# A change to a kernel

A Trainium2 kernel in raw Bass. Each change is traced through the code before it is run; then its result is given, and at the end why.

## The inputs

From the reference program:

~~~python
kernel_name = 'mk_decoder_preln_d1_seqx_r8_ea71b9'
~~~

The reference program's inputs, by name, type and shape:

~~~text
x: float32 [16, 128, 256]
fside_S2_0: float32 [128]
ctx_2048: float32 [16, 128, 256]
L0_attn_Wq: float32 [256, 256]
L0_attn_bq: float32 [256]
L0_attn_Wk: float32 [256, 256]
L0_attn_bk: float32 [256]
L0_attn_Wv: float32 [256, 256]
L0_attn_bv: float32 [256]
L0_attn_Wo: float32 [256, 256]
L0_attn_bo: float32 [256]
L0_xattn_k: float32 [16, 256]
L0_ffn_gate_w: float32 [16, 256]
L0_ffn_expert_gate_up: float32 [16, 352, 256]
L0_ffn_expert_down: float32 [16, 256, 176]
L0_ffn_shared_gate_up: float32 [1408, 256]
L0_ffn_shared_down: float32 [256, 704]
L0_ffn_shared_gate_vec: float32 [1, 256]
~~~

## The kernel

This version passes the check below. Parts that the changes do not touch are left out, as marked.

~~~python
from contextlib import ExitStack
import numpy as np
import concourse.bass as bass
from concourse import mybir
ALU = mybir.AluOpType
ACT = mybir.ActivationFunctionType
F32 = mybir.dt.float32
F16 = mybir.dt.float16
BF16 = mybir.dt.bfloat16
X = mybir.AxisListType.X
P = 128
E = 256
KC = E // P
HEADS, HD = 16, 16
GROUPS, SIDE = 16, 8
# ... lines 16 to 25 stand in the diff
AW = R0 + 20
GU = KC * 2 * CHUNK
STAGE = GU + DT * E
class Row:
    def __init__(self, b, half, par):
        self.b, self.half, self.par = b, half, par
def numbered(b):
    return Row(b, b // 2, b % 2)
class Signal:
    def __init__(self, sem, per):
        self.sem, self.per = sem, per
    def value(self, row, k=None, back=0):
        k = self.per if k is None else k
        return row.b * self.per + (k - back * self.per)
    def wait(self, eng, row, k=None, back=0):
        if isinstance(row.b, int) and row.b < back:
            return
        eng.wait_ge(self.sem, self.value(row, k, back))
def build(nc, x, ctx_in, w_attn, w_moe, toep, bias_qk, bias_v, bias_o, skip,
          trig, causal, ident, halves, out):
    NB = x.shape[0]
    stack = ExitStack()
    with stack:
# ... lines 49 to 52 left out
        def signal(name, per=1):
            return Signal(sem(name), per)
        wa = [sb(f"w_attn_{n}", [P, KC, AW], F16) for n in ("hi", "lo")]
# ... lines 56 to 67 left out
        id_sb = sb("identity", [P, P])
# ... lines 69 to 77 left out
        xn = [sb(f"x_norm{n}", [P, E]) for n in range(3)]
        minus_half = sb("minus_half", [P, 1])
        tT = [sb(f"lhs_t_{n}", [P, KC, P], F16) for n in ("hi", "lo")]
        qkb = sb("qk_biased", [P, 8, P])
        qk = sb("qk_cos_then_roped", [P, 2, 2, P])
        rs = sb("rope_sin", [P, 2, 2, P])
        kmask = sb("k_by_parity", [P, 2, KC, P])
        v_f = sb("v_biased", [P, HEADS, HD])
# ... lines 86 to 100 left out
        sks = sb("skip_sum", [P, KC, GROUPS])
        skc = sb("skip_out", [P, KC, P])
        late = iter(np.cumsum([0, E, E, CHUNK, CHUNK, DPAD, DPAD]).tolist())
        def take(n, dt=F32):
            at = next(late)
# ... lines 106 to 109 left out
        lg = sb("logits", [P, EXPERTS + 8 - TOP])
# ... lines 111 to 114 left out
        ex = sb("router_exp", [P, EXPERTS])
        gth = sb("gate_tanh", [P, 1])
        esel = sb("router_sel", [P, EXPERTS])
        esum = sb("router_sum", [P, 1])
        erec = sb("router_recip", [P, 1])
        cw = [sb(f"expert_weight{i}", [P, NR]) for i in range(2)]
        th = take(CHUNK)
        ga = take(CHUNK)
        hh = take(DPAD)
# ... lines 124 to 127 left out
        pg, pu, ph, pacc = bank("ps_gate"), bank("ps_up"), bank("ps_inner_t"), bank("ps_out")
        pf = stack.enter_context(nc.psum_tensor("ps_front", [P, 4, 512], F32))
# ... lines 130 to 148 left out
        lhs_lo = signal("lhs_lo", 2)
# ... lines 150 to 171 left out
        x1_ready = signal("x1_ready")
# ... lines 173 to 185 left out
        x2_ready = signal("x2_ready")
        xn3_T = signal("xn3_transposed")
        xT_hi = signal("moe_x_hi")
        xT_lo = signal("moe_x_lo")
# ... lines 190 to 196 stand in the diff
        cw_ready = signal("expert_weight_ready", 2)
        NC = NCHUNK
        gate_ready = signal("gate_ready", NC)
        up_ready = signal("up_ready", NC)
        tanh_done = signal("tanh_done", NC)
        gate_done = signal("gate_done", NC)
        inner_done = signal("inner_done", NC)
        inner_T = signal("inner_transposed", NC)
        inner_hi = signal("inner_hi", NC)
        inner_lo = signal("inner_lo", NC)
        down_done = signal("down_done", NC)
        y_ready = signal("y_ready")
        ring = lambda g: pf[:, g, :]
# ... lines 210 to 250 stand in the diff
            eng.wait_ge(s_const, NCONST)
            for (semaphore, _), value in zip(waits, values):
                eng.wait_ge(semaphore, value)
        none = lambda *a: None
        block = stack.enter_context(nc.Block())
        @block.sync
        def _(sp):
            def load_x(row):
                if not (isinstance(row.b, int) and row.b < 2):
                    wait_apart(sp, (normed[0].sem, normed[0].value(row, back=2)),
                               (xb_ready.sem, xb_ready.value(row, back=2)))
                sp.dma_start(x_sb[row.par][:], x[row.b]).then_inc(s_x[row.par], 16)
            def load_ctx(row):
                if not (isinstance(row.b, int) and row.b < 2):
                    wait_apart(sp, (vc_T.sem, vc_T.value(row, back=2)))
                sp.dma_start(c_sb[row.par][:], ctx_in[row.b]).then_inc(s_c[row.par], 16)
            def store_row(row):
                wait_apart(sp, (y_ready.sem, y_ready.value(row)))
                sp.dma_start(out[row.b], x2[row.par][:]).then_inc(s_y[row.par], 16)
# ... lines 270 to 292 left out
            with sp.Fori(0, (NB - 6) // 2) as i:
# ... lines 294 to 296 left out
                store_row(Row(2 * i + 3, i + 1, 1))
                load_x(Row(2 * i + 7, i + 3, 1))
                load_ctx(Row(2 * i + 6, i + 3, 0))
            store_row(numbered(NB - 4))
            load_ctx(numbered(NB - 1))
            for r in range(NB - 3, NB):
                store_row(numbered(r))
            for par in range(2):
                sp.wait_ge(s_y[par], 16 * (NB // 2))
        @block.tensor
# ... lines 307 to 325 stand in the diff
            def project_v(pe, row):
# ... lines 327 to 333 stand in the diff
                def piece(pe, row):
                    if half == 0:
                        roped.wait(pe, row)
                        k_masked.wait(pe, row)
                        qk_biased.wait(pe, row)
                        v_done.wait(pe, row)
                    else:
                        exped.wait(pe, row, 2)
                    for bank in (2, 3):
                        nc.tensor.matmul(ring(bank).rearrange("p (s n) -> p s n", n=P), id_b[:], causal_b[:].rearrange("p (a n) -> p a n", a=1).broadcast_to([P, 4, P]),
                                         start=True, stop=False, skip_group_check=True)
                    for c in range(KC):
                        for e in range(2):
                            for g in range(2 * half, 2 * half + 2):
                                rows = slice(32 * g, 32 * g + 32)
                                s = 2 * c + e
                                last = nc.tensor.matmul(ring(2 + g % 2)[:, s * P:(s + 1) * P], qk[rows, 0, c, :],
                                                        kmask[rows, e, c, :], start=False, stop=True,
                                                        skip_group_check=True)
                    last.then_inc(scored.sem, 1)
                return piece
            def t_probs(g):
                def piece(pe, row):
                    exped.wait(pe, row, g + 1)
                    if g < 2:
                        exped.wait(pe, row, g + 3)
                    else:
                        pT_lo.wait(pe, row, g - 1)
                    for s in range(4):
                        last = nc.tensor.transpose(ring(2 + g % 2)[:, s * P:(s + 1) * P], sm[:, g, s, :], id_sb[:])
                    last.then_inc(probs_T.sem, 1)
                return piece
            def attend(pe, row):
# ... lines 367 to 376 left out
            def t_attn(pe, row):
# ... lines 378 to 381 left out
            def out_proj(pe, row):
                lhs_hi.wait(pe, row, 2)
                lhs_lo.wait(pe, row, 2)
                for kc in range(KC):
                    for a, b, first, end in products(kc == 0, kc == KC - 1):
                        last = nc.tensor.matmul(ring(2)[:, 0:E], tT[a][:, kc, :], wa[b][:, kc, O0:O0 + E],
                                                start=first, stop=end)
                last.then_inc(wo_ready.sem, 1)
            def t_vc(pe, row):
# ... lines 391 to 397 stand in the diff
                        last = nc.tensor.transpose(ring(0)[:, at:at + P], src[:, c * P:(c + 1) * P], id_sb[:])
                last.then_inc(vc_T.sem, 1)
            def conv(half):
                def piece(pe, row):
                    kv_hi.wait(pe, row, half + 1)
                    kv_lo.wait(pe, row, half + 1)
                    if half == 0:
                        vc_ready.wait(pe, row)
                        xT_lo.wait(pe, row, back=1)
                        if isinstance(row.b, int) and row.b == 0:
# ... lines 408 to 421 left out
            def t_conv(pe, row):
# ... lines 423 to 427 left out
            def t_norm3(pe, row):
# ... lines 429 to 432 left out
            def router(pe, row):
# ... lines 434 to 443 left out
                last.then_inc(routed.sem, 1)
# ... lines 445 to 450 left out
            def gate(pe, row, c):
# ... lines 452 to 461 left out
            def up(pe, row, c):
                if c == 0:
                    inner_done.wait(pe, row, back=1)
                else:
                    inner_done.wait(pe, row, c)
                half_product(pu, 1, pe, row, c, up_ready)
            def turn(pe, row, c):
                inner_done.wait(pe, row, c + 1)
                if c == 0:
                    pe.wait_ge(s_pad, 1)
                    inner_lo.wait(pe, row, back=1)
                else:
                    inner_lo.wait(pe, row, c)
                for t in range(DT):
                    last = nc.tensor.transpose(ph[:, t * P:(t + 1) * P], hh[:, t * P:(t + 1) * P], id_sb[:])
                last.then_inc(inner_T.sem, 1)
            def down(pe, row, c):
                inner_hi.wait(pe, row, c + 1)
                inner_lo.wait(pe, row, c + 1)
                if c == 0:
                    y_ready.wait(pe, row, back=1)
                for t in range(DT):
                    for a, b, first, end in products(c == 0 and t == 0, c == NC - 1 and t == DT - 1):
                        last = nc.tensor.matmul(pacc[:, 0:E], hT[a][:, t, :], wd[b][:, c, t, :],
                                                start=first, stop=end)
                last.then_inc(down_done.sem, 1)
# ... lines 488 to 498 stand in the diff
            def lhs_split(n):
                def piece(act, row):
                    (xn_T, o_T)[n].wait(act, row)
                    if n == 0:
# ... lines 503 to 509 stand in the diff
                def piece(act, row):
                    (q_ready, k_ready)[side].wait(act, row)
                    cos_done.wait(act, row, back=1)
# ... lines 513 to 519 stand in the diff
            def split_v(act, row):
                v_done.wait(act, row)
                av_ready.wait(act, row, back=1)
                nc.scalar.activation(v_sb[0][:, :, 0:HD], v_f[:], ACT.Copy).then_inc(v_hi.sem, 1)
            def exp_probs(g):
                def piece(act, row):
                    maxed.wait(act, row, g + 1)
                    probs_T.wait(act, row, g + 1, back=1)
                    for s in range(4):
                        last = nc.scalar.activation(sm[:, g, s, :], ring(2 + g % 2)[:, s * P:(s + 1) * P],
                                                    ACT.Exp, bias=mx[:, g, s:s + 1])
                    last.then_inc(exped.sem, 1)
                return piece
            def copy_probs(g):
                def piece(act, row):
                    probs_T.wait(act, row, g + 1)
                    av_ready.wait(act, row, back=1)
                    nc.scalar.activation(pT[0][:, g, :, :].rearrange("p s n -> p (s n)"), ring(2 + g % 2),
                                         ACT.Copy).then_inc(pT_hi.sem, 1)
                return piece
            def split_kv(half):
                def piece(act, row):
                    kv_ready.wait(act, row, half + 1)
                    conv_ready.wait(act, row, half + 1, back=1)
                    groups = slice(8 * half, 8 * half + 8)
                    nc.scalar.activation(kvh[0][:, :, groups, :], kv[:, :, groups, :], ACT.Copy)\
                        .then_inc(kv_hi.sem, 1)
                return piece
            def copy_vc(act, row):
# ... lines 549 to 552 left out
                nc.scalar.activation(vcT[:].rearrange("p a c n -> p (a c n)"), ring(0),
                                     ACT.Copy).then_inc(vc_ready.sem, 1)
            def moe_x_hi(act, row):
                xn3_T.wait(act, row)
                if not (isinstance(row.b, int) and row.b < 2):
# ... lines 558 to 570 stand in the diff
                    act.wait_ge(s_w_lo, 2 * NC)
                if c == 0:
                    gate_done.wait(act, row, back=1)
                else:
                    gate_done.wait(act, row, c)
                nc.scalar.activation(th[:], pg[:, 0:CHUNK], ACT.Tanh, scale=0.5 / WS).then_inc(tanh_done.sem, 1)
            def turn(act, row, c):
                inner_T.wait(act, row, c + 1)
                if c == 0:
                    down_done.wait(act, row, back=1)
                else:
                    down_done.wait(act, row, c)
                nc.scalar.activation(hT[0][:].rearrange("p t n -> p (t n)"), ph[:, 0:DPAD],
                                     ACT.Copy).then_inc(inner_hi.sem, 1)
            act.wait_ge(s_const, NCONST)
            act.wait_ge(s_wa, 16)
            nc.scalar.activation(wa[0][:].rearrange("p k n -> p (k n)"), stage_a, ACT.Copy,
                                 scale=WS).then_inc(s_wa_hi, 1)
            def split_toeplitz(act):
                act.wait_ge(s_toep, 16)
                nc.scalar.activation(toep_w[0][:].rearrange("p g c n -> p (g c n)"), scratch[:], ACT.Copy,
                                     scale=WS).then_inc(s_t_hi, 1)
            def prepare(act, c):
                if c == 0:
                    split_toeplitz(act)
                act.wait_ge(s_stage[c % 2], 16 * (c // 2 + 1))
                nc.scalar.activation(wgu[0][:, c].rearrange("p k s n -> p (k s n)"), stage[c % 2][:, 0:GU],
# ... lines 598 to 609 stand in the diff
            def norm(n, src_of, ready, used):
                def stats(dve, row):
                    ready(dve, row)
                    nc.vector.bn_stats(st6[n][:], src_of(row)).then_inc(ln_step[n].sem, 1)
# ... lines 614 to 616 left out
                    nc.vector.tensor_scalar(var[n][:], mv[n][:, 1:2], EPS, None, ALU.add)\
                        .then_inc(ln_step[n].sem, 1)
                def result(dve, row):
                    rstd_ready[n].wait(dve, row)
                    used.wait(dve, row, back=1)
                    nc.vector.tensor_scalar(xn[n][:], src_of(row), mv[n][:, 0:1], rstd[n][:],
                                            ALU.subtract, ALU.mult).then_inc(normed[n].sem, 1)
                return stats, result
            norm1 = norm(0, lambda row: x_sb[row.par][:],
                         lambda dve, row: dve.wait_ge(s_x[row.par], row.half * 16 + 16), xn_T)
            norm2 = norm(1, lambda row: x1[:], lambda dve, row: x1_ready.wait(dve, row), vc_T)
            norm3 = norm(2, lambda row: x2[row.par][:], lambda dve, row: x2_ready.wait(dve, row), xn3_T)
# ... lines 629 to 642 stand in the diff
                v_hi.wait(dve, row)
                nc.vector.tensor_tensor(v_sb[1][:, :, 0:HD], v_f[:], v_sb[0][:, :, 0:HD], ALU.subtract)\
                    .then_inc(v_lo.sem, 1)
            def split_probs(g):
                def piece(dve, row):
                    pT_hi.wait(dve, row, g + 1)
                    nc.vector.tensor_tensor(pT[1][:, g, :, :].rearrange("p s n -> p (s n)"), ring(2 + g % 2),
                                            pT[0][:, g, :, :].rearrange("p s n -> p (s n)"), ALU.subtract)\
                        .then_inc(pT_lo.sem, 1)
                return piece
            def rope(side):
                def piece(dve, row):
                    qk_biased.wait(dve, row, side + 1)
                    scored.wait(dve, row, back=1)
                    cos = trig_sb[:, side, 0:1, :].broadcast_to([P, 2, P])
                    nc.vector.tensor_tensor(qk[:, side], qkb[:, 4 * side:4 * side + 2, :], cos, ALU.mult)\
                        .then_inc(cos_done.sem, 1)
                    cos_done.wait(dve, row, side + 1)
                    sin_done.wait(dve, row, side + 1)
                    nc.vector.tensor_tensor(qk[:, side], qk[:, side], rs[:, side], ALU.add).then_inc(roped.sem, 1)
                return piece
            def mask_keys(dve, row):
# ... lines 665 to 669 left out
            def row_max(g):
                def piece(dve, row):
                    scored.wait(dve, row, g // 2 + 1)
                    nc.vector.tensor_reduce(mx[:, g, :], ring(2 + g % 2).rearrange("p (s n) -> p s n", n=P), X,
                                            ALU.max, negate=True).then_inc(maxed.sem, 1)
                return piece
            def normalise(dve, row):
# ... lines 677 to 682 left out
                nc.vector.tensor_tensor(o_sb[:].rearrange("p (h d) -> p h d", d=HD), o[:, :, 0:HD],
                                        rsum[:].rearrange("p (h a) -> p h a", a=1).broadcast_to([P, HEADS, HD]),
                                        ALU.mult).then_inc(o_ready.sem, 1)
            def residual1(dve, row):
# ... lines 687 to 689 left out
                nc.vector.scalar_tensor_tensor(out=x1[:], in0=ring(2)[:, 0:E], scalar=1.0 / WS, in1=xb[:],
                                               op0=ALU.mult, op1=ALU.add).then_inc(x1_ready.sem, 1)
            def skip_sum(dve, row):
                sk_mul.wait(dve, row)
                sk_out.wait(dve, row, back=1)
                nc.vector.tensor_reduce(sks[:].rearrange("p c g -> p (c g)"),
                                        sk2[:].rearrange("p c (g i) -> p (c g) i", i=SIDE),
                                        X, ALU.add).then_inc(sk_sum.sem, 1)
            def gate_conv(half, c):
                def piece(dve, row):
# ... lines 700 to 714 left out
                    nc.vector.tensor_reduce(o2[:, c, half * 64:half * 64 + 64],
                                            z[:, k % 2 * 512:k % 2 * 512 + 512].rearrange("p (n i) -> p n i", i=SIDE),
                                            X, ALU.add).then_inc(gsum.sem, 1)
                return piece
            def residual2(dve, row):
                o2_T.wait(dve, row)
                if not (isinstance(row.b, int) and row.b < 2):
                    dve.wait_ge(s_y[row.par], row.half * 16)
                nc.vector.scalar_tensor_tensor(out=x2[row.par][:], in0=ring(0)[:, 0:E], scalar=1.0 / WS, in1=x1[:],
                                               op0=ALU.mult, op1=ALU.add).then_inc(x2_ready.sem, 1)
            def moe_x_lo(dve, row):
                xT_hi.wait(dve, row)
                nc.vector.tensor_tensor(xT[row.par][1][:].rearrange("p c n -> p (c n)"), ring(1)[:, 0:E],
                                        xT[row.par][0][:].rearrange("p c n -> p (c n)"), ALU.subtract)\
                    .then_inc(xT_lo.sem, 1)
            def logits(dve, row):
                routed.wait(dve, row)
# ... lines 732 to 743 stand in the diff
                    .then_inc(pick_done.sem, 1)
                pick_done.wait(dve, row, 2)
                ex_ready.wait(dve, row)
                nc.vector.scalar_tensor_tensor(out=esel[:], in0=picked[:, 0:EXPERTS], scalar=-NEG, in1=ex[:],
                                               op0=ALU.is_equal, op1=ALU.mult).then_inc(sel_done.sem, 1)
                sel_done.wait(dve, row, 1)
                nc.vector.reduce_sum(esum[:], esel[:], X).then_inc(sel_done.sem, 1)
# ... lines 751 to 761 stand in the diff
                if c == 0:
                    inner_done.wait(dve, row, back=1)
                else:
                    inner_done.wait(dve, row, c)
                nc.vector.scalar_tensor_tensor(out=ga[:], in0=th[:], scalar=1.0, in1=pg[:, 0:CHUNK],
                                               op0=ALU.add, op1=ALU.mult).then_inc(gate_done.sem, 1)
            def turn(dve, row, c):
                inner_hi.wait(dve, row, c + 1)
                nc.vector.tensor_tensor(hT[1][:].rearrange("p t n -> p (t n)"), ph[:, 0:DPAD],
                                        hT[0][:].rearrange("p t n -> p (t n)"), ALU.subtract)\
                    .then_inc(inner_lo.sem, 1)
            def up(dve, row, c):
                gate_done.wait(dve, row, c + 1)
# ... lines 775 to 788 stand in the diff
                        out=hh[:, 0:CHUNK], in0=pu[:, 0:CHUNK], scalar=cw[row.par][:, EXPERTS:NR],
                        in1=ga[:], op0=ALU.mult, op1=ALU.mult)
                last.then_inc(inner_done.sem, 1)
            def finish(dve, row):
                down_done.wait(dve, row)
                nc.vector.scalar_tensor_tensor(out=x2[row.par][:], in0=pacc[:, 0:E], scalar=1.0 / WS,
                                               in1=x2[row.par][:], op0=ALU.mult, op1=ALU.add)\
                    .then_inc(y_ready.sem, 1)
            nc.vector.memset(v_sb[0][:, :, HD:HD + 1], 1.0).then_inc(s_once, 1)
            nc.vector.memset(v_sb[1][:, :, HD:HD + 1], 0.0).then_inc(s_once, 1)
            nc.vector.memset(lg[:, EXPERTS:], NEG).then_inc(s_once, 1)
# ... lines 800 to 802 left out
            nc.vector.tensor_copy(id_b[:], id_sb[:]).then_inc(s_once, 1)
            nc.vector.tensor_copy(causal_b[:], causal_sb[:]).then_inc(s_once, 1)
            nc.vector.tensor_scalar(skip64[:], skip_sb[:], WS, None, ALU.mult).then_inc(s_once, 1)
# ... lines 806 to 809 left out
            def split_toeplitz(dve):
                dve.wait_ge(s_t_hi, 1)
                nc.vector.scalar_tensor_tensor(out=toep_w[1][:].rearrange("p g c n -> p (g c n)"), in0=scratch[:],
                                               scalar=WS, in1=toep_w[0][:].rearrange("p g c n -> p (g c n)"),
                                               op0=ALU.mult, op1=ALU.subtract).then_inc(s_t_lo, 1)
            def prepare(dve, c):
                if c == 0:
                    split_toeplitz(dve)
                for n, (w, at, rearr) in enumerate(((wgu, slice(0, GU), "p k s n -> p (k s n)"),
                                                    (wd, slice(GU, STAGE), "p t n -> p (t n)"))):
                    dve.wait_ge(s_w_hi, 2 * c + n + 1)
                    nc.vector.scalar_tensor_tensor(out=w[1][:, c].rearrange(rearr), in0=stage[c % 2][:, at],
                                                   scalar=WS, in1=w[0][:, c].rearrange(rearr), op0=ALU.mult,
                                                   op1=ALU.subtract).then_inc(s_w_lo, 1)
# ... lines 824 to 839 stand in the diff
            def add_bias(pool, row):
                pool.wait_ge(s_x[row.par], row.half * 16 + 16)
                x1_ready.wait(pool, row, back=1)
                nc.gpsimd.tensor_tensor(xb[:], x_sb[row.par][:], bo_sb[:], ALU.add).then_inc(xb_ready.sem, 1)
            def rope_sin(side):
                def piece(pool, row):
                    qk_biased.wait(pool, row, side + 1)
                    roped.wait(pool, row, side + 1, back=1)
                    sin = trig_sb[:, side, 1:2, :].broadcast_to([P, 2, P])
                    nc.gpsimd.tensor_tensor(rs[:, side], qkb[:, 4 * side + 2:4 * side + 4, :], sin, ALU.mult)\
                        .then_inc(sin_done.sem, 1)
                return piece
            def products_kv(half):
                def piece(pool, row):
                    vc_ready.wait(pool, row)
                    if isinstance(row.b, int) and row.b == 0:
                        pool.wait_ge(s_t_hi, 1)
                        pool.wait_ge(s_t_lo, 1)
                    G2 = GROUPS // 2
                    cols = slice(half * 64, half * 64 + 64)
                    for c in range(KC):
                        vT = vcT[:, 0, c, cols].rearrange("p (h a i) -> p h a i", a=1, i=SIDE)
                        cT = vcT[:, 1, c, cols].rearrange("p (h j a) -> p h j a", a=1, j=SIDE)
                        last = nc.gpsimd.tensor_tensor(
                            kv[:, c, half * G2:(half + 1) * G2, :].rearrange("p h (j i) -> p h j i", i=SIDE),
                            cT.broadcast_to([P, G2, SIDE, SIDE]), vT.broadcast_to([P, G2, SIDE, SIDE]), ALU.mult)
                    last.then_inc(kv_ready.sem, 1)
                return piece
            def split_kv(half):
                def piece(pool, row):
                    kv_hi.wait(pool, row, half + 1)
                    groups = slice(8 * half, 8 * half + 8)
                    nc.gpsimd.tensor_tensor(kvh[1][:, :, groups, :], kv[:, :, groups, :], kvh[0][:, :, groups, :],
                                            ALU.subtract).then_inc(kv_lo.sem, 1)
                return piece
            def skip_products(pool, row):
                sk_sum.wait(pool, row, back=1)
                nc.gpsimd.tensor_tensor(sk1[:], vcT[:, 0], vcT[:, 1], ALU.mult).then_inc(sk_mul.sem, 1)
                sk_mul.wait(pool, row, 1)
                nc.gpsimd.tensor_tensor(sk2[:], sk1[:],
                                        skip64[:].rearrange("p (a n) -> p a n", a=1).broadcast_to([P, KC, P]),
                                        ALU.mult).then_inc(sk_mul.sem, 1)
            def skip_out(pool, row):
                sk_sum.wait(pool, row)
                o2_ready.wait(pool, row, back=1)
                nc.gpsimd.tensor_tensor(skc[:].rearrange("p c (g j) -> p (c g) j", j=SIDE),
                                        vcT[:, 1].rearrange("p c (g j) -> p (c g) j", j=SIDE),
                                        sks[:].rearrange("p c (g a) -> p (c g) a", a=1)
                                        .broadcast_to([P, KC * GROUPS, SIDE]), ALU.mult).then_inc(sk_out.sem, 1)
            def conv_out(pool, row):
# ... lines 890 to 892 left out
                nc.gpsimd.tensor_tensor(o2f[:], o2[:], skc[:], ALU.add).then_inc(o2_ready.sem, 1)
            def root(n):
                def piece(pool, row):
                    ln_step[n].wait(pool, row)
                    nc.gpsimd.tensor_tensor(rstd[n][:], var[n][:], minus_half[:], ALU.pow)\
                        .then_inc(rstd_ready[n].sem, 1)
                return piece
            nc.gpsimd.memset(minus_half[:], -0.5).then_inc(s_half, 1)
            pool.wait_ge(s_half, 1)
# ... lines 902 to 912 stand in the diff
    exps = -np.arange(0, HD, 2, dtype=np.float32) / np.float32(HD)
    thetas = np.repeat(np.power(np.float32(10000.0), exps), 2)
    angles = (pos * thetas[None, :]).astype(np.float32)
    sign = np.where(np.arange(HD) % 2 == 0, -1.0, 1.0)
    cos = np.cos(angles).T
    sin = np.sin(angles).T * sign[:, None]
    both = np.stack([np.tile(cos, (P // HD, 1)), np.tile(sin, (P // HD, 1))], axis=1).astype(np.float32)
    return np.stack([both * np.float32(HD ** -0.5), both], axis=1)
def constants():
    at = np.arange(P)
    return {
        "trig": rope_tables(),
        "causal": np.where(at[None, :] > at[:, None], NEG, 0.0).astype(np.float32),
        "ident": np.eye(P, dtype=np.float32),
        "halves": np.stack([(at // HD) % 2 == 0, (at // HD) % 2 == 1], axis=1).astype(np.float32),
    }
def by_rows(w):
    return w.reshape(KC, P, -1).transpose(1, 0, 2)
def attention_weights(Wq, Wk, Wv, Wo, gate_w, gate_vec):
    swap = np.arange(E) ^ 1
    pad = np.zeros((E, AW - R0 - NR), np.float32)
# ... lines 934 to 942 stand in the diff
    dn[:, :CHUNK] = downs.reshape(NCHUNK, CHUNK, E)
    dn = dn.reshape(NCHUNK, DT, P, E).transpose(0, 2, 1, 3).reshape(NCHUNK, P, DT * E)
    return np.concatenate([gu, dn], axis=2)
def toeplitz(k):
    padded = np.concatenate([np.zeros((GROUPS, P - 1), np.float32), k], axis=1)
    at = P - 1 + np.arange(2 * P)[None, :] - np.arange(P)[:, None]
    return padded[:, at].transpose(1, 0, 2).reshape(P, GROUPS, 2, P)
def bias_columns(bq, bk):
    swap = np.arange(E) ^ 1
    return np.stack([b.reshape(KC, P)[c] for b in (bq, bq[swap], bk, bk[swap]) for c in range(KC)], axis=1)
# ... lines 953 to 976 left out
~~~

## The check

Each version is built for the chip and then run in the instruction-level simulator with its race detector on. The run must end, and the outputs must be finite and agree with the reference within bounds. A version can fail by a data race, a semaphore race, a deadlock, NaN or inf, wrong values, a read of memory that it has not written, or a refusal by the build. The simulator fills memory that was never written with NaN and refuses most reads of bytes that still belong to an earlier tile.

## Change 1, to the kernel above

~~~diff
--- before.py
+++ after.py
@@ -16,10 +16,11 @@
 EXPERTS, TOP, INTER, SHARED = 16, 4, 176, 704
 CHUNK = 2 * INTER
 NCHUNK = (EXPERTS * INTER + SHARED) // CHUNK
-NSPARSE = EXPERTS * INTER // CHUNK
+NSHARED = SHARED // CHUNK
 DT = 3
 DPAD = DT * P
 WS = 64.0
+SILU = 0.5 / (WS * WS)
 EPS = 1e-5
 NEG = -1e30
 QK, V0, O0, R0, NR = 8 * P, 8 * P, 8 * P + E, 8 * P + 2 * E, EXPERTS + 1
@@ -190,7 +191,8 @@
         routed = signal("router_logits")
         lg_ready = signal("logits_ready")
         lmax_ready = signal("logit_max_ready")
-        ex_ready = signal("router_exp_ready", 2)
+        gth_ready = signal("shared_gate_tanh_ready")
+        ex_ready = signal("router_exp_ready")
         top_ready = signal("top8_ready")
         pick_done = signal("pick_done", 2)
         sel_done = signal("select_done", 3)
@@ -210,41 +212,46 @@
         def products(first, last):
             terms = ((0, 0), (0, 1), (1, 0))
             return [(a, b, first and n == 0, last and n == 2) for n, (a, b) in enumerate(terms)]
-        ATT, MIX = 0, 1
-        def step(eng, att, mix, moe, pieces, gate, turn, up, down, finish, fill=None):
-            rows = (att, mix)
+        ATT, MIX, MOE = 0, 1, 2
+        def step(eng, att, mix, moe, prev, pieces, gate, turn, up, down, finish, fill=None):
+            rows = (att, mix, moe)
             def run(at):
                 for which, piece in pieces.get(at, ()):
                     if rows[which] is not None:
                         piece(eng, rows[which])
             for c in range(NC):
+                before = (moe, c - 1) if c > 0 else (prev, NC - 1)
+                if before[0] is not None:
+                    turn(eng, *before)
                 if moe is not None:
-                    if c > 0:
-                        turn(eng, moe, c - 1)
                     gate(eng, moe, c)
                     up(eng, moe, c)
                 if fill is not None:
                     fill(c)
                 run(2 * c)
-                if moe is not None and c > 0:
-                    down(eng, moe, c - 1)
+                if before[0] is not None:
+                    down(eng, *before)
+                    if c == 0:
+                        finish(eng, prev)
                 run(2 * c + 1)
-            if moe is not None:
-                turn(eng, moe, NC - 1)
-                down(eng, moe, NC - 1)
-                finish(eng, moe)
         def steps(eng, *fns, prepare=None):
             def fill(first):
                 return prepare and (lambda c: prepare(eng, first + c // 2) if c % 2 else None)
-            step(eng, numbered(0), None, None, *fns, fill=fill(0))
-            step(eng, numbered(1), numbered(0), None, *fns, fill=fill(NC // 2))
-            step(eng, numbered(2), numbered(1), numbered(0), *fns)
-            step(eng, numbered(3), numbered(2), numbered(1), *fns)
+            step(eng, numbered(0), None, None, None, *fns, fill=fill(0))
+            step(eng, numbered(1), numbered(0), None, None, *fns, fill=fill(NC // 2))
+            step(eng, numbered(2), numbered(1), numbered(0), None, *fns)
+            step(eng, numbered(3), numbered(2), numbered(1), numbered(0), *fns)
             with eng.Fori(0, (NB - 4) // 2) as i:
-                step(eng, Row(2 * i + 4, i + 2, 0), Row(2 * i + 3, i + 1, 1), Row(2 * i + 2, i + 1, 0), *fns)
-                step(eng, Row(2 * i + 5, i + 2, 1), Row(2 * i + 4, i + 2, 0), Row(2 * i + 3, i + 1, 1), *fns)
-            step(eng, None, numbered(NB - 1), numbered(NB - 2), *fns)
-            step(eng, None, None, numbered(NB - 1), *fns)
+                step(eng, Row(2 * i + 4, i + 2, 0), Row(2 * i + 3, i + 1, 1), Row(2 * i + 2, i + 1, 0),
+                     Row(2 * i + 1, i, 1), *fns)
+                step(eng, Row(2 * i + 5, i + 2, 1), Row(2 * i + 4, i + 2, 0), Row(2 * i + 3, i + 1, 1),
+                     Row(2 * i + 2, i + 1, 0), *fns)
+            step(eng, None, numbered(NB - 1), numbered(NB - 2), numbered(NB - 3), *fns)
+            step(eng, None, None, numbered(NB - 1), numbered(NB - 2), *fns)
+            turn, down, finish = fns[2], fns[4], fns[5]
+            turn(eng, numbered(NB - 1), NC - 1)
+            down(eng, numbered(NB - 1), NC - 1)
+            finish(eng, numbered(NB - 1))
         NCONST = 16 * 8
         def wait_apart(eng, *waits):
             values = [v if isinstance(v, int) else eng.to_reg(v) for _, v in waits]
@@ -307,19 +314,20 @@
         def _(pe):
             def t_norm(pe, row):
                 normed[0].wait(pe, row)
-                x1_ready.wait(pe, row, back=1)
+                lhs_lo.wait(pe, row, back=1)
                 for c in range(KC):
-                    last = nc.tensor.transpose(ring(2)[:, c * P:(c + 1) * P], xn[0][:, c * P:(c + 1) * P], id_sb[:])
+                    last = nc.tensor.transpose(ring(3)[:, c * P:(c + 1) * P], xn[0][:, c * P:(c + 1) * P], id_sb[:])
                 last.then_inc(xn_T.sem, 1)
             def project_qk(pe, row):
                 lhs_hi.wait(pe, row, 1)
                 lhs_lo.wait(pe, row, 1)
+                x1_ready.wait(pe, row, back=1)
                 for side, ready in ((0, q_ready), (1, k_ready)):
                     for t in range(4):
                         col = (4 * side + t) * P
                         for kc in range(KC):
                             for a, b, first, end in products(kc == 0, kc == KC - 1):
-                                last = nc.tensor.matmul(ring(3 - side)[:, t * P:(t + 1) * P],
+                                last = nc.tensor.matmul(ring(2 + side)[:, t * P:(t + 1) * P],
                                                         wa[a][:, kc, col:col + P], tT[b][:, kc, :],
                                                         start=first, stop=end)
                     last.then_inc(ready.sem, 1)
@@ -327,7 +335,7 @@
                 qk_biased.wait(pe, row, 1)
                 for kc in range(KC):
                     for a, b, first, end in products(kc == 0, kc == KC - 1):
-                        last = nc.tensor.matmul(ring(3)[:, 0:E], tT[a][:, kc, :], wa[b][:, kc, V0:V0 + E],
+                        last = nc.tensor.matmul(ring(2)[:, 0:E], tT[a][:, kc, :], wa[b][:, kc, V0:V0 + E],
                                                 start=first, stop=end)
                 last.then_inc(v_ready.sem, 1)
             def scores(half):
@@ -391,7 +399,7 @@
                 normed[1].wait(pe, row)
                 pe.wait_ge(s_c[row.par], row.half * 16 + 16)
                 lg_ready.wait(pe, row, back=1)
-                ex_ready.wait(pe, row, back=1)
+                gth_ready.wait(pe, row, back=1)
                 for n, src in ((0, xn[1]), (1, c_sb[row.par])):
                     for c in range(KC):
                         at = (2 * n + c) * P
@@ -488,11 +496,12 @@
             pe.wait_ge(s_const, NCONST)
             pe.wait_ge(s_wa_lo, 1)
             pe.wait_ge(s_once, 7)
-            pieces = {2: [(ATT, t_norm), (MIX, t_vc)], 4: [(ATT, project_qk)], 5: [(ATT, project_v)],
-                      6: [(MIX, conv(0))], 7: [(ATT, scores(0))], 9: [(MIX, conv(1))], 10: [(ATT, scores(1))],
-                      12: [(ATT, t_probs(0)), (ATT, t_probs(1))], 13: [(MIX, t_conv)],
-                      14: [(ATT, t_probs(2)), (ATT, t_probs(3))], 15: [(MIX, t_norm3)],
-                      16: [(ATT, attend)], 17: [(ATT, t_attn), (MIX, router)], 19: [(ATT, out_proj)]}
+            pieces = {0: [(MIX, out_proj)], 2: [(ATT, t_norm)], 4: [(MIX, t_vc), (ATT, project_qk)],
+                      6: [(ATT, project_v)], 8: [(ATT, scores(0))], 10: [(MIX, conv(0))],
+                      12: [(ATT, scores(1))], 13: [(MIX, conv(1))],
+                      14: [(ATT, t_probs(0)), (ATT, t_probs(1))],
+                      16: [(MIX, t_conv)], 17: [(ATT, t_probs(2)), (ATT, t_probs(3))],
+                      18: [(MIX, t_norm3), (ATT, attend)], 19: [(MIX, router), (ATT, t_attn)]}
             steps(pe, pieces, gate, turn, up, down, none)
         @block.scalar
         def _(act):
@@ -503,7 +512,7 @@
                         wo_ready.wait(act, row, back=1)
                     else:
                         v_ready.wait(act, row)
-                    nc.scalar.activation(tT[0][:].rearrange("p c n -> p (c n)"), ring(2 + n)[:, 0:E],
+                    nc.scalar.activation(tT[0][:].rearrange("p c n -> p (c n)"), ring(3)[:, 0:E],
                                          ACT.Copy).then_inc(lhs_hi.sem, 1)
                 return piece
             def biased(side):
@@ -513,7 +522,7 @@
                     sin_done.wait(act, row, back=1)
                     for t in range(4):
                         n = 4 * side + t
-                        last = nc.scalar.activation(qkb[:, n, :], ring(3 - side)[:, t * P:(t + 1) * P],
+                        last = nc.scalar.activation(qkb[:, n, :], ring(2 + side)[:, t * P:(t + 1) * P],
                                                     ACT.Identity, bias=bqk_sb[:, n:n + 1], scale=1.0 / WS)
                     last.then_inc(qk_biased.sem, 1)
                 return piece
@@ -558,13 +567,15 @@
                     up_ready.wait(act, row, back=2)
                 nc.scalar.activation(xT[row.par][0][:].rearrange("p c n -> p (c n)"), ring(1)[:, 0:E],
                                      ACT.Copy).then_inc(xT_hi.sem, 1)
+            def gate_tanh(act, row):
+                routed.wait(act, row)
+                cw_ready.wait(act, row, 1, back=1)
+                nc.scalar.activation(gth[:], ring(0)[:, EXPERTS:NR], ACT.Tanh, scale=0.5 / WS)\
+                    .then_inc(gth_ready.sem, 1)
             def router_exp(act, row):
                 lmax_ready.wait(act, row)
                 sel_done.wait(act, row, back=1)
-                cw_ready.wait(act, row, back=1)
                 nc.scalar.activation(ex[:], lg[:, 0:EXPERTS], ACT.Exp, bias=lmax[:]).then_inc(ex_ready.sem, 1)
-                nc.scalar.activation(gth[:], ring(0)[:, EXPERTS:NR], ACT.Tanh, scale=0.5 / WS)\
-                    .then_inc(ex_ready.sem, 1)
             def gate(act, row, c):
                 gate_ready.wait(act, row, c + 1)
                 if isinstance(row.b, int) and row.b == 0 and c == 0:
@@ -598,12 +609,14 @@
                                      ACT.Copy, scale=WS).then_inc(s_w_hi, 1)
                 nc.scalar.activation(wd[0][:, c].rearrange("p t n -> p (t n)"), stage[c % 2][:, GU:STAGE],
                                      ACT.Copy, scale=WS).then_inc(s_w_hi, 1)
-            pieces = {2: [(ATT, lhs_split(0)), (MIX, copy_vc)], 4: [(ATT, biased(0)), (ATT, biased(1))],
-                      5: [(MIX, split_kv(0))], 6: [(ATT, split_v)], 7: [(ATT, exp_probs(0)), (ATT, exp_probs(1))],
-                      8: [(MIX, split_kv(1))], 10: [(ATT, exp_probs(2)), (ATT, exp_probs(3))],
-                      12: [(ATT, copy_probs(0)), (ATT, copy_probs(1))],
-                      14: [(ATT, copy_probs(2)), (ATT, copy_probs(3))], 15: [(MIX, moe_x_hi)],
-                      17: [(ATT, lhs_split(1)), (MIX, router_exp)]}
+            pieces = {0: [(MOE, router_exp)], 2: [(ATT, lhs_split(0))],
+                      4: [(MIX, copy_vc), (ATT, biased(0)), (ATT, biased(1))],
+                      6: [(MIX, split_kv(0))], 8: [(ATT, split_v), (MIX, split_kv(1))],
+                      10: [(ATT, exp_probs(0)), (ATT, exp_probs(1))],
+                      13: [(ATT, exp_probs(2)), (ATT, exp_probs(3))],
+                      14: [(ATT, copy_probs(0)), (ATT, copy_probs(1))],
+                      17: [(ATT, copy_probs(2)), (ATT, copy_probs(3))],
+                      18: [(MIX, moe_x_hi)], 19: [(MIX, gate_tanh), (ATT, lhs_split(1))]}
             steps(act, pieces, gate, turn, none, none, none, prepare=prepare)
         @block.vector
         def _(dve):
@@ -629,14 +642,14 @@
             def lhs_split(n):
                 def piece(dve, row):
                     lhs_hi.wait(dve, row, n + 1)
-                    nc.vector.tensor_tensor(tT[1][:].rearrange("p c n -> p (c n)"), ring(2 + n)[:, 0:E],
+                    nc.vector.tensor_tensor(tT[1][:].rearrange("p c n -> p (c n)"), ring(3)[:, 0:E],
                                             tT[0][:].rearrange("p c n -> p (c n)"), ALU.subtract)\
                         .then_inc(lhs_lo.sem, 1)
                 return piece
             def v_bias(dve, row):
                 v_ready.wait(dve, row)
                 nc.vector.scalar_tensor_tensor(
-                    out=v_f[:], in0=ring(3)[:, 0:E].rearrange("p (h d) -> p h d", d=HD), scalar=1.0 / WS,
+                    out=v_f[:], in0=ring(2)[:, 0:E].rearrange("p (h d) -> p h d", d=HD), scalar=1.0 / WS,
                     in1=bv_sb[:].rearrange("p (h d) -> p h d", d=HD), op0=ALU.mult, op1=ALU.add)\
                     .then_inc(v_done.sem, 1)
             def split_v(dve, row):
@@ -732,12 +745,16 @@
                 ex_ready.wait(dve, row, back=1)
                 nc.vector.tensor_scalar(lg[:, 0:EXPERTS], ring(0)[:, 0:EXPERTS], 1.0 / WS, None, ALU.mult)\
                     .then_inc(lg_ready.sem, 1)
+                gth_ready.wait(dve, row)
+                inner_done.wait(dve, row, back=2)
+                nc.vector.tensor_scalar(cw[row.par][:, EXPERTS:NR], gth[:], 1.0, 0.5 * SILU, ALU.add, ALU.mult)\
+                    .then_inc(cw_ready.sem, 1)
+            def top(dve, row):
                 wait_apart(dve, (lg_ready.sem, lg_ready.value(row)))
                 nc.vector.max(top8[:], lg[:, 0:EXPERTS]).then_inc(top_ready.sem, 1)
                 top_ready.wait(dve, row)
                 nc.vector.tensor_scalar(lmax[:], top8[:, 0:1], -1.0, None, ALU.mult).then_inc(lmax_ready.sem, 1)
             def choose(dve, row):
-                k = 0.5 / (WS * WS)
                 nc.vector.tensor_copy(picks[:, 0:TOP], top8[:, 0:TOP]).then_inc(pick_done.sem, 1)
                 wait_apart(dve, (pick_done.sem, pick_done.value(row, 1)))
                 nc.vector.match_replace(out=picked[:], in_to_replace=picks[:], in_values=lg[:], imm_value=-NEG)\
@@ -751,11 +768,7 @@
                 sel_done.wait(dve, row, 2)
                 nc.vector.reciprocal(erec[:], esum[:]).then_inc(sel_done.sem, 1)
                 sel_done.wait(dve, row, 3)
-                if not (isinstance(row.b, int) and row.b < 2):
-                    inner_done.wait(dve, row, back=2)
-                nc.vector.tensor_scalar(cw[row.par][:, 0:EXPERTS], esel[:], erec[:], k, ALU.mult, ALU.mult)\
-                    .then_inc(cw_ready.sem, 1)
-                nc.vector.tensor_scalar(cw[row.par][:, EXPERTS:NR], gth[:], 1.0, 0.5 * k, ALU.add, ALU.mult)\
+                nc.vector.tensor_scalar(cw[row.par][:, 0:EXPERTS], esel[:], erec[:], SILU, ALU.mult, ALU.mult)\
                     .then_inc(cw_ready.sem, 1)
             def gate(dve, row, c):
                 tanh_done.wait(dve, row, c + 1)
@@ -775,14 +788,17 @@
                 up_ready.wait(dve, row, c + 1)
                 if c == 0:
                     inner_T.wait(dve, row, back=1)
-                    cw_ready.wait(dve, row)
+                    cw_ready.wait(dve, row, 1)
                 else:
                     inner_T.wait(dve, row, c)
-                if c < NSPARSE:
+                    if c == NSHARED:
+                        cw_ready.wait(dve, row)
+                if c >= NSHARED:
                     for n in range(2):
                         cols = slice(n * INTER, (n + 1) * INTER)
+                        at = 2 * (c - NSHARED) + n
                         last = nc.vector.scalar_tensor_tensor(
-                            out=hh[:, cols], in0=pu[:, cols], scalar=cw[row.par][:, 2 * c + n:2 * c + n + 1],
+                            out=hh[:, cols], in0=pu[:, cols], scalar=cw[row.par][:, at:at + 1],
                             in1=ga[:, cols], op0=ALU.mult, op1=ALU.mult)
                 else:
                     last = nc.vector.scalar_tensor_tensor(
@@ -824,16 +840,18 @@
                 if c == NC - 1:
                     dve.wait_ge(s_w_lo, 2 * NC)
                     nc.vector.memset(hh[:, CHUNK:DPAD], 0.0).then_inc(s_pad, 1)
-            pieces = {0: [(ATT, norm1[0]), (MIX, norm2[0])], 1: [(ATT, norm1[1]), (MIX, norm2[1])],
-                      2: [(ATT, lhs_split(0))], 5: [(ATT, rope(0)), (ATT, rope(1))],
-                      6: [(ATT, mask_keys), (ATT, v_bias)], 7: [(ATT, split_v), (ATT, row_max(0)), (ATT, row_max(1))],
-                      8: [(MIX, gate_conv(0, 0)), (MIX, gate_conv(0, 1))],
-                      10: [(ATT, row_max(2)), (ATT, row_max(3)), (MIX, skip_sum)],
-                      11: [(MIX, gate_conv(1, 0))], 12: [(MIX, gate_conv(1, 1)), (ATT, split_probs(0)), (ATT, split_probs(1))],
-                      13: [(MIX, residual2), (MIX, norm3[0])],
-                      14: [(MIX, norm3[1]), (ATT, split_probs(2)), (ATT, split_probs(3))],
-                      15: [(MIX, moe_x_lo)], 16: [(ATT, normalise)],
-                      17: [(ATT, lhs_split(1)), (MIX, logits), (MIX, choose)], 19: [(ATT, residual1)]}
+            pieces = {0: [(ATT, norm1[0]), (MOE, top), (MIX, residual1), (MIX, norm2[0]), (ATT, norm1[1])],
+                      2: [(ATT, lhs_split(0)), (MIX, norm2[1]), (MOE, choose)],
+                      5: [(ATT, rope(0))], 6: [(ATT, rope(1)), (ATT, mask_keys), (ATT, v_bias)],
+                      8: [(ATT, split_v), (ATT, row_max(0)), (ATT, row_max(1))],
+                      10: [(MIX, skip_sum), (MIX, gate_conv(0, 0))],
+                      12: [(MIX, gate_conv(0, 1)), (ATT, row_max(2)), (ATT, row_max(3))],
+                      13: [(MIX, gate_conv(1, 0))],
+                      14: [(MIX, gate_conv(1, 1)), (ATT, split_probs(0)), (ATT, split_probs(1))],
+                      16: [(MIX, residual2), (MIX, norm3[0]), (MIX, norm3[1])],
+                      17: [(ATT, split_probs(2)), (ATT, split_probs(3))],
+                      18: [(MIX, moe_x_lo), (ATT, normalise)],
+                      19: [(MIX, logits), (ATT, lhs_split(1))]}
             steps(dve, pieces, gate, turn, up, none, finish, prepare=prepare)
         @block.gpsimd
         def _(pool):
@@ -902,11 +920,9 @@
             pool.wait_ge(s_once, 7)
             pool.wait_ge(s_const, NCONST)
             pieces = {0: [(ATT, root(0)), (MIX, root(1))],
-                      2: [(MIX, products_kv(0)), (MIX, products_kv(1))],
-                      5: [(ATT, rope_sin(0)), (ATT, rope_sin(1)), (MIX, split_kv(0))],
-                      8: [(MIX, split_kv(1)), (MIX, skip_products)],
-                      10: [(MIX, skip_out)], 12: [(MIX, conv_out)], 13: [(MIX, root(2))],
-                      16: [(ATT, add_bias)]}
+                      4: [(MIX, products_kv(0)), (ATT, rope_sin(0)), (ATT, rope_sin(1)), (MIX, products_kv(1)),
+                          (MIX, split_kv(0)), (MIX, split_kv(1)), (MIX, skip_products)],
+                      10: [(MIX, skip_out)], 14: [(MIX, conv_out)], 16: [(MIX, root(2)), (ATT, add_bias)]}
             steps(pool, pieces, none, none, none, none, none)
 def rope_tables():
     pos = np.arange(P, dtype=np.float32)[:, None]
@@ -934,9 +950,9 @@
     w = np.concatenate([Wq, Wq[:, swap], Wk, Wk[:, swap], Wv, Wo, gate_w.T, gate_vec.T, pad], axis=1)
     return by_rows(w).reshape(P, KC * AW)
 def expert_weights(egu, ed, sgu, sd):
-    gates = np.concatenate([egu[:, :INTER].reshape(-1, E), sgu[:SHARED]])
-    ups = np.concatenate([egu[:, INTER:].reshape(-1, E), sgu[SHARED:]])
-    downs = np.concatenate([ed.transpose(0, 2, 1).reshape(-1, E), sd.T])
+    gates = np.concatenate([sgu[:SHARED], egu[:, :INTER].reshape(-1, E)])
+    ups = np.concatenate([sgu[SHARED:], egu[:, INTER:].reshape(-1, E)])
+    downs = np.concatenate([sd.T, ed.transpose(0, 2, 1).reshape(-1, E)])
     gu = np.stack([gates.reshape(NCHUNK, CHUNK, KC, P), ups.reshape(NCHUNK, CHUNK, KC, P)])
     gu = gu.transpose(1, 4, 3, 0, 2).reshape(NCHUNK, P, GU)
     dn = np.zeros((NCHUNK, DPAD, E), np.float32)
~~~

### Trace

1. Hunks, in order.
- Constants: `NSPARSE` gives way to `NSHARED` = 704 // 352 = 2; `SILU` is new. NC = 3520 / 352 = 10.
- Signals: `gth_ready` is new; `ex_ready` goes from 2 per row to 1.
- `step`: gains `prev`; the last chunk's turn, down and finish of a row move into the next step's c = 0.
- PE: `t_norm` moves from bank 2 to 3, q from 3 to 2, k from 2 to 3, v from 3 to 2. Waits on `lhs_lo`, `x1_ready` and `gth_ready` change, and the piece table is new.
- ACT: bank indices, a separate `gate_tanh`, a new table.
- DVE: bank indices; `logits` writes the shared column of `cw`; `top` is split off; `choose` writes the 16 expert columns; `up` treats chunks 0 and 1 as shared; new table.
- Pool: new table.
- Host: shared expert rows come first in gates, ups and downs.

2. Row indices. Steps with (att, mix, moe, prev): (0,-,-,-), (1,0,-,-), (2,1,0,-), (3,2,1,0). Loop i = 0 gives (4,3,2,1) and (5,4,3,2). The last trip ends at (NB-1, NB-2, NB-3, NB-4); then (-, NB-1, NB-2, NB-3), (-,-,NB-1,NB-2), and the explicit tail for NB-1. `Row(2 * i + 1, i, 1)` has half i and parity 1, which is right. Every row gets ten turns, ten downs and one finish.

3. Chunk 9 carried over c = 0. PE runs turn(prev,9), gate(moe,0), up(moe,0), `out_proj`, down(prev,9). DVE runs turn(prev,9), gate(moe,0), up(moe,0), its run-0 pieces, then finish(prev). DVE `up` at c = 0 waits for `inner_T` of prev, which PE issues first. `pacc` is restarted by down(moe,0) in c = 1, behind `y_ready.wait(pe, row, back=1)`. DVE reaches finish once `residual1` has met `wo_ready`, and PE issues `out_proj` before down. No cycle.

4. `x2` and stores. Can `residual2` of row m overwrite `x2` of row m-2, finished only in this step? finish(prev = m-2) is at c = 0, `residual2` is at run 16 and waits `s_y[row.par]` at `row.half * 16`, which counts the stores of the earlier rows of that parity. On SP, `load_x` of 2i+7 follows `store_row` of 2i+3. That row's finish is in the step with att 2i+6, before the load's reader. `load_ctx(numbered(NB - 1))` follows the store of NB-4, finished at c = 0 of the step with att NB-1, and its reader is one step later. Closed for the printed stores; three loop lines are left out.

5. Banks 2 and 3.
- `t_norm`(a) overwrites bank 3, last read by lhs_split(1) of a-1; `lhs_lo.wait(pe, row, back=1)` waits for the count 2a, both splits.
- `project_qk` writes q to bank 2, last read by `residual1` of a-1; `x1_ready.wait(pe, row, back=1)` covers it. k goes to bank 3 after `lhs_lo.wait(pe, row, 1)`, so the norm transposes have been read.
- v overwrites q in bank 2 behind `qk_biased.wait(pe, row, 1)`. `scores(0)` waits for all of `qk_biased` and `v_done`.
- `tT` is overwritten by lhs_split(0) only after `wo_ready` of the previous row, and by lhs_split(1) after `v_ready`.
All closed by those waits. Bodies of `attend` and `t_attn` are left out; the reader `ring(3)` for n = 1 matches the old `ring(2 + n)`.

6. `xb` and `x1`. Pool `add_bias`(a) at run 16 waits `x1_ready` of a-1, set at run 0 of the same step. `residual1`(a) reads it in the next step. x1 is rewritten once per step at run 0 and last read by `residual2` at run 16 on the same DVE, whose `x2_ready` feeds norm3's waits. Closed.

7. Router values. For row m: logits in the step where it is mix, then top, exp and choose where it is moe. `cw_ready` counts 2m+1 after logits, 2m+2 after choose, then 2m+3. `up` at c = 0 waits 2m+1, and at c = 2 waits 2m+2; choose is at run 2, that is c = 1, before it. Chunk c ≥ 2 uses columns 2(c-2)+n, 0 to 15 for c = 2 to 9; chunks 0 and 1 use column 16. The host order is the same, downs included. `gate_tanh` overwrites `gth` after 2m-1, the shared write of row m-1. `inner_done` at back=2 protects `cw[par]`, and choose of that row follows logits on DVE. The next logits write of `lg` is after choose's match_replace, and after `ex_ready` of the previous row. Closed, and the numbers agree with the old formula.

8. Bank 0 at run 19. Old order: the tanh read came behind `lmax_ready`, hence after the logits read. Now ACT reads `ring(0)[:, EXPERTS:NR]` and DVE reads `ring(0)[:, 0:EXPERTS]`, both on `routed` alone. Is either ordered? `gth_ready` is waited on by DVE only after its read was issued, and ACT waits only on `routed` and an older `cw_ready`. So two reads of one bank are unordered. The Trainium skill's PSUM page says ScalarE-read with VectorE-read on one bank and quadrant collides on the chip. Here both are reads, in disjoint columns, so no byte's value depends on order in a model of memory; as a reported conflict it stays open. DVE arrives after `normalise`, ACT after `moe_x_hi`, so both may be released by `routed` together. The later overwrite by `t_vc` waits for both `lg_ready` and `gth_ready`.

9. Deadlock through the new tables.
- Run 0: DVE norm1[0], top, `residual1`, norm2[0], norm1[1]; Pool root(0), root(1); ACT exp needs `lmax` from top. PE `out_proj` needs splits of the previous step.
- Runs 2 to 8: norm2[1] precedes `t_vc`; Pool's products and rope_sin need ACT run 4; split_kv(0) and (1) need ACT runs 6 and 8; ACT's split_v needs DVE `v_bias` at 6, which needs PE run 6.
- Runs 8 to 13: DVE `skip_sum` at 10 needs Pool after ACT 8; scores(1) at 12 needs ACT exp at 10; DVE row_max(2) follows; ACT exp at 13.
- Runs 14 to 19: split_probs(0,1) follow copies; conv_out, `t_conv`, `residual2`, root(2), norm3, `t_norm3`, `moe_x_hi`, `moe_x_lo`, `attend`, normalise, router, `t_attn`, lhs_split(1). PE's router needs `xT_lo`, issued before normalise; `t_attn` needs normalise, issued before logits.
Every wait points backwards in this order.

10. First rows. In steps 0 and 1 the prepare chunks 0 to 4 and 5 to 9 are unchanged, and `th` and `ga` are first used by gate in step 2. `Signal.wait` returns for row 0 or 1 with back=2, so dropping the explicit guard on `inner_done` is harmless.

11. Operands. `gate_tanh` is ACT from PSUM to SBUF; the `cw` write takes SBUF input and two immediates on DVE; no Pool instruction touches PSUM. No new buffer is added.

12. Weighing. Orders, counts and index maps close. The riskiest new access is the tanh read of bank 0 beside the logits read: as data it closes because both only read and `t_vc` waits for both, yet the bank is shared without order, which leaves a real chance of a reported conflict. The forecast is a pass, with that conflict as the chief alternative.

Verdict before the run: it passes the check (chance of passing: 66 in 100).

### Result

The version failed with a data race.

~~~text
PsumBankConflict: PSUM bank conflict (core 0): Activation READ(ps_front) and the earlier DVE READ(ps_front) both use PSUM bank 4, partitions 0-31, and nothing orders them: the earlier instruction is DVE instruction #98 and engine Activation is only synchronized with DVE instructions through #95.
Prior Instruction I-5166 : DVE TensorScalarPtr wait:S[router_logits]>=1 out=[dt.float32@logits_set:[[20, 128], [1, 16]]] in=[dt.float32@ps_front_set:[[2048, 128], [1, 16]], 0.015625] op0=AluOpType.mult reverse0=False op1=AluOpType.bypass reverse1=False apply_transpose=False is_tensor_scalar_addr=False is_scalar_tensor_tensor=False is_tensor_tensor_scan=False negate_second_output=False  update:S[logits_ready]++1
Current Instruction I-4126 : ACT Activation wait:S[router_logits]>=1 out=[dt.float32@gate_tanh_set:[[1, 128], [1, 1]]] in=[dt.float32@ps_front_set+16:[[2048, 128], [1, 1]], 0, 0.0078125, 0] func=ActivationFunctionType.Tanh  update:S[shared_gate_tanh_ready]++1
~~~

## Trying a fix

Step 8 found this: DVE #98, the `logits` read of `ring(0)`, and the `gate_tanh` read at offset 16 share bank 4, while Activation knows DVE only through #95. A repair can order the reads; waiting for `lg_ready` in `gate_tanh` restores the old direction and leaves DVE's later `gth_ready` wait intact.

~~~diff
--- before.py
+++ after.py
@@ -570,4 +570,5 @@
             def gate_tanh(act, row):
                 routed.wait(act, row)
+                lg_ready.wait(act, row)
                 cw_ready.wait(act, row, 1, back=1)
                 nc.scalar.activation(gth[:], ring(0)[:, EXPERTS:NR], ACT.Tanh, scale=0.5 / WS)\
~~~

`logits` increments `lg_ready` before it waits for `gth_ready`, so the new wait closes no cycle, and row m needs m + 1 increments. The next increment comes after DVE has waited for this tanh. `t_vc` still waits for both reads before overwriting bank 0. No space is added. The remaining risk is another bank conflict or a race at a later step, especially around left-out bodies, that this early failure hid. Chance of passing: 84 in 100.

The patched version passed the check.

The pass confirms that the reads are now ordered and that no second fault showed in the check; the patched version was not run on a chip. The patch cures the fault and keeps the early tanh. It gives up the overlap of the two reads, and `lhs_split(1)` on ACT now also stands behind the DVE read. Making DVE wait for the tanh before its bank read would order the pair as well.

## Why change 1 failed

The deciding rule is in the Trainium skill's PSUM page: two engines on one bank and quadrant at the same time collide, reads against reads included, disjoint columns too. Before the change the tanh followed the Exp, whose `lmax_ready.wait(act, row)` came from DVE after `lg_ready`; that chain kept the two reads apart. On a chip, overlapping reads raise `PSUM_COLLISION` and mostly return wrong data; whether these two short reads would overlap is not run.

The trace in hindsight. Step 8 found the exact pair, quoted both reads and recalled that the skill page makes read against read a collision. It then went wrong at "as a reported conflict it stays open". That left open whether the check reports a conflict in which no value changes. The check runs with a race detector on, and the step had already shown that nothing orders the reads. Both waits on `routed` were printed, so a failure was the forecast to make there.

Step 12's "Orders, counts and index maps close" is false for orders, and the step repeated the error by weighing a proven unordered access as a mere chance. Step 8's remark that `t_vc` waits for both reads is true, but it protects only the later overwrite. Step 7's "Closed" holds for the values and order of `cw`, `gth` and `lg`, not for the bank. The trace named no second fault, and the run of the patched version showed none.

To carry over. When a PSUM read is split from a chain that ordered it and two engines then wait on the same matmul signal, check their accesses by bank and quadrant, reads against reads and disjoint columns included. A later wait between the engines does not order reads already issued.
